# A change to a kernel

A Trainium2 kernel in raw Bass. Each change is traced through the code before it is run; then its result is given, and at the end why.

## The inputs

The reference program's inputs, by name, type and shape:

~~~text
x: float32 [64, 64, 128]
ctx_1024: float32 [64, 64, 128]
g_xattn: float32 [1]
g_ffn: float32 [1]
L0_xattn_ln1_g: float32 [128]
L0_xattn_ln1_b: float32 [128]
L0_xattn_ln2_g: float32 [128]
L0_xattn_ln2_b: float32 [128]
L0_xattn_Wq: float32 [128, 128]
L0_xattn_Wk: float32 [128, 128]
L0_xattn_Wv: float32 [128, 128]
L0_xattn_Wfc: float32 [128, 128]
L0_ffn_Wg: float32 [128, 8]
L0_ffn_Ws1: float32 [128, 256]
L0_ffn_Ws3: float32 [128, 256]
L0_ffn_Ws2: float32 [256, 128]
L0_ffn_We1: float32 [8, 128, 256]
L0_ffn_We3: float32 [8, 128, 256]
L0_ffn_We2: float32 [8, 256, 128]
~~~

## The kernel

This version passes the check below. Parts that the changes do not touch are left out, as marked.

~~~python
from contextlib import ExitStack
import concourse.bass as bass
from concourse import mybir
ALU = mybir.AluOpType
ACT = mybir.ActivationFunctionType
AX_X = mybir.AxisListType.X
F32 = mybir.dt.float32
F32R = mybir.dt.float32r
I32 = mybir.dt.int32
P = 128
EPS = 1e-5
def gated_attention_and_experts(nc, x, ctx_in, g_xattn, g_ffn, ln1_g, ln1_b, ln2_g, ln2_b,
                                wq, wk, wv, wfc, wg, ws1, ws3, ws2, we1, we3, we2, out, w_dram):
    B, L, D = x.shape
    E, _, F = we1.shape
    HEADS = 16
    HD = D // HEADS
    SCALE = float(HD) ** -0.5
    NT = B * L // P
    HG = HEADS // 2
    CG = HG * HD
    NE = E + 1
    FH = F // P
    CH = 4
    NC = NT // CH
    CT = CH * P
    UP = 2 * F
    EW = UP + FH * D
    WALL = NE * EW
    WSL = 2 * P
    SPLITS = WALL // WSL
    WS_FROM = NT - 1 - SPLITS
    T = B * L
    ROWS = CT
    SLOTS = (2 * T + E * (ROWS - 1)) // ROWS
    JMAX = T // ROWS
    DYN = SLOTS - E
    XROWS = (E - 1) * T + (DYN + 1) * ROWS
    XW = D + 2
    NOWHERE = 1000.0
    ZROWS = 8
    YROWS = 2 * T + SLOTS * ROWS
    XALL = -(-XROWS // (P * ZROWS)) * P * ZROWS
    WBUF = 3
    RING = 6
    XBUF = 4
    SHARED = NC
    BEFORE = 6
    UNITS = SHARED + SLOTS
    GROUPS = [(0, 8), (8, 16), (16, 24), (24, 28), (28, 32)]
    NG = len(GROUPS)
    VW = 2 * HD + 2
    NHP = HEADS // 2
    assert B % 2 == 0 and L == 64 and D == P and WALL % WSL == 0 and 0 < WS_FROM < 6 and T % ROWS == 0 and NT == 32
    xt = x.rearrange("(t b) l d -> (b l) t d", b=2)
    ct = ctx_in.rearrange("(t b) l d -> (b l) t d", b=2)
    ot = out.rearrange("(t b) l d -> (b l) t d", b=2)
    xs = nc.dram_tensor("expert_rows", (XALL, XW), F32).ap()
    ys = nc.dram_tensor("token_sums", (YROWS, D), F32).ap()
    with ExitStack() as stack:
        def sb(name, shape, dt=F32):
            return stack.enter_context(nc.sbuf_tensor(name, shape, dt))
        def sem(name):
            return stack.enter_context(nc.semaphore(name))
# ... lines 65 to 79 left out
        gate3 = sb("gate3", [P, 1])
        ident = sb("ident", [P, P])
        head_ab = sb("head_ab", [P, 2, HG])
        head_mask = sb("head_mask", [P, HG])
# ... lines 84 to 86 left out
        var_x = sb("var_x", [P, 1])
        var_b_eps = sb("var_b_eps", [P, 2])
        rstd_b = sb("rstd_b", [P, 2, 2])
        scale_in = sb("scale_in", [P, 2, 2])
        minus_half = sb("minus_half", [P, 2])
        eps = sb("eps", [P, 2])
        norm = sb("norm", [P, 2, 2, D])
        sT = sb("sT", [P, 2, D])
        tT = sb("tT", [P, 2, D])
        k_st = sb("k_st", [P, 2, 2, L])
        k_mask = sb("k_mask", [P, 2, 2, HG, L])
        qT = sb("qT", [P, 2, P])
        v_mov = sb("v_mov", [P, 2, NHP, 2, VW])
        row_max = sb("row_max", [P, 2, HEADS])
        prob = sb("prob", [P, 2, HEADS, L])
        probT = sb("probT", [P, 2, NHP, P])
        inv_sum = sb("inv_sum", [P, NHP, 2])
        attn = sb("attn", [P, 2, D])
        attnT = sb("attnT", [P, 2, D])
        stats2 = sb("stats2", [P, 6])
        mv2 = sb("mv2", [P, 2, 2])
        xT_f32 = sb("xT_f32", [P, 2, D])
        order = sb("order", [P, E])
        top1 = sb("top1", [P, NT])
        top2 = sb("top2", [P, NT])
        rank = sb("rank", [P, NT])
        share = sb("share", [P, NT])
        GT = max(z - a for a, z in GROUPS)
        gate_tmp = sb("gate_tmp", [P, 5, GT * E])
        chosen = sb("chosen", [P, E * GT])
# ... lines 117 to 126 left out
        earlier = sb("earlier", [P, E, E])
# ... lines 128 to 146 left out
        yrows = prob[:, :, :, :].rearrange("p b h k -> p (b h k)")[:, FH * CT:2 * FH * CT].rearrange("p (m q) -> p m q", m=2)
        act_g = probT[:, :, :, :].rearrange("p b h q -> p (b h q)")[:, 0:FH * CT].rearrange("p (f q) -> p f q", f=FH)
        yT = k_mask[:, :, :, :, :].rearrange("p b s h k -> p (b s h k)")[:, 0:2 * CT].rearrange("p (m q) -> p m q", m=2)
        xrows = c_sb[:, 0:XBUF * CH, :].rearrange("p (m k) d -> p m k d", m=XBUF)
# ... lines 151 to 153 left out
        h_lo = sb("h_lo", [P, 2, FH, CT], F32R)
        def by_tile(v):
            return v.rearrange("p (t e) -> p t e", e=E)
        ps = stack.enter_context(nc.psum_tensor("ps", [P, 8, 512], F32))
        p_in = ps[:, 0, 0:2 * D].rearrange("p (a d) -> p a d", a=2)
        p_x2 = ps[:, 0, 2 * D:3 * D]
        p_x2_turn = ps[:, 6, 0:D]
        p_x2_late = ps[:, 7, 0:D]
        p_q = ps[:, 1, 0:P]
        p_v = ps[:, 1, 256:256 + 2 * CG].rearrange("p (a h d) -> p a h d", a=2, d=HD)
        p_s = ps[:, 2:4, :].rearrange("p g (h k) -> p (g h) k", k=L)
        p_pT = ps[:, 4:6, :]
        p_o = ps[:, 6, 0:NHP * 2 * VW].rearrange("p (h b v) -> p h b v", h=NHP, b=2)
        p_out = ps[:, 7, 0:D]
        p_k = ps[:, 7, D:D + P]
        p_rank = ps[:, 7, 2 * D:2 * D + P]
        p_totals = ps[:, 7, 2 * D + 64:2 * D + 64 + E]
        p_logit = ps[:, 7, 2 * D:2 * D + NT * E].rearrange("p (t e) -> p t e", e=E)
        x_in = [sem(f"x_in{i}") for i in range(4)]
        c_in = [sem(f"c_in{i}") for i in range(4)]
        w_in = sem("w_in")
        small_in = sem("small_in")
        w_slice_in = [sem(f"w_slice_in{i}") for i in range(RING)]
        out_done = sem("out_done")
        ident_zero = sem("ident_zero")
        consts_ready = sem("consts_ready")
        mask_step = sem("mask_step")
        mask_ready = sem("mask_ready")
        v_static = sem("v_static")
        gate_ready = sem("gate_ready")
        stats_done = sem("stats_done")
# ... lines 185 to 194 left out
        k_out = sem("k_out")
        q_out = sem("q_out")
        v_out = sem("v_out")
        k_masked = sem("k_masked")
        s_ready = sem("s_ready")
        max_done = sem("max_done")
        s_shifted = sem("s_shifted")
        exp_done = sem("exp_done")
        prob_turned = sem("prob_turned")
        probT_done = sem("probT_done")
        o_ready = sem("o_ready")
        inv_done = sem("inv_done")
        attn_ready = sem("attn_ready")
        attn_turned = sem("attn_turned")
        attnT_ready = sem("attnT_ready")
        fc_ready = sem("fc_ready")
        x2_ready = sem("x2_ready")
        stats2_done = sem("stats2_done")
        aggr2_done = sem("aggr2_done")
        xT_f32_ready = sem("xT_f32_ready")
        xn2_ready = sem("xn2_ready")
        xn2_turned = sem("xn2_turned")
        xT_lo_ready = sem("xT_lo_ready")
        w_hi_ready = sem("w_hi_ready")
        w_split = sem("w_split")
        logits_ready = sem("logits_ready")
        gate_exp = sem("gate_exp")
# ... lines 222 to 233 left out
        ranked = sem("ranked")
# ... lines 235 to 255 left out
        FIRST, LAST = -3, NT + 5
        def attention_steps(step, first, unit):
            for t in range(FIRST, LAST + 1):
                step(t, t % 2)
                if t == NT:
                    first()
                if NT < t < LAST:
                    unit(t - NT - 1)
        EARLY = LAST - NT - 1
        def expert_units(unit):
            for n in range(EARLY, UNITS):
                unit(n)
        def within(i):
            return not isinstance(i, int) or 0 <= i < NT
        def reused(i, n=2):
            return not isinstance(i, int) or i >= n
        def up_bank(f, which):
            return 2 * (1 - f) + which
        def slot_of(n):
            return n - BEFORE if BEFORE <= n < BEFORE + SLOTS else None
        def chunk_of(n):
            return n if n < BEFORE else n - SLOTS
        def w_of(n, low):
            s = slot_of(n)
            if s is not None and s >= E:
                return (wbuf_lo if low else wbuf_hi)[:, (s - E) % WBUF, :]
            e = E if s is None else s
            return (w_lo if low else w_hi)[:, e * EW:(e + 1) * EW]
        def w_up(n, low, which, f):
            at = which * F + f * P
            return w_of(n, low)[:, at:at + P]
        def w_down(n, low, f):
            at = UP + f * D
            return w_of(n, low)[:, at:at + D]
        def x_chunk(n):
            return chunk_of(n) if slot_of(n) is None else slot_of(n) % 2
        def xT_tile(t, i):
            flat = t[:, :, :].rearrange("p c t -> p (c t)")
            return flat[:, i * P:(i + 1) * P] if isinstance(i, int) else flat[:, bass.ts(i, P)]
        def splits(t):
            return not isinstance(t, int) or WS_FROM <= t < WS_FROM + SPLITS
        def w_slice(t):
            t = t - WS_FROM
            return slice(t * WSL, (t + 1) * WSL) if isinstance(t, int) else bass.ts(t, WSL)
        GATE_STEP = [14, 22, 30, 34, None]
        COUNT_STEP = [16, 24, 32, 36, None]
        RANK_STEP = [17, 25, 33, 37, None]
        TAIL_UNIT = 4
        TURN_FROM = 1
        def turned_in(n):
            if n == BEFORE - 1:
                return [BEFORE, BEFORE + 1]
            return [n + 2] if n >= BEFORE and slot_of(n + 2) is not None else []
        def scatter_tiles(t):
            if 18 <= t < NT:
                return range(t - 18, t - 17)
            return {NT: [14], NT + 1: [15], NT + 2: [16, 17], NT + 3: [18, 19], NT + 4: [20, 21],
                    NT + 5: [22, 23]}.get(t, [])
        def x2_bank(t):
            return p_x2 if t <= NT else p_x2_turn if t == NT + 1 else p_x2_late
        IN_FROM = [0, 4, 8, 20]
# ... lines 317 to 325 left out
            def load_slice(j):
                if j >= RING:
                    sp.wait_ge(w_split, j - RING + 1)
                e, part = divmod(j, 3)
                if part < 2:
                    src = ((we1, we3)[part][e] if e < E else (ws1, ws3)[part])
                    to = w_raw[:, j % RING, :]
                else:
                    src = (we2[e] if e < E else ws2).rearrange("(h f) d -> f h d", f=P)
                    to = w_raw[:, j % RING, :].rearrange("p (h d) -> p h d", h=FH)
                sp.dma_start(to, src).then_inc(w_slice_in[j % RING], 16)
            def clear_rows(n):
                sp.dma_start(blocks[n], zeros[:, :]).then_inc(rows_zero, 16)
# ... lines 339 to 346 left out
            def load_rows(s):
                at = s * T if s < E else sp.value_load(slot_row[0:1, s - E:s - E + 1], min_val=0, max_val=XROWS - ROWS)
                if s >= XBUF:
                    sp.wait_ge(rows_lo, s - XBUF + 1)
                rows = xs[at:at + ROWS, :] if s < E else xs[bass.ds(at, ROWS), :]
                sp.dma_start(xrows[:, s % XBUF, :, :].rearrange("p k d -> p (k d)"),
                             rows.rearrange("(p r) d -> p (r d)", p=P)).then_inc(xrows_in[s % XBUF], 16)
            def load_weights(s):
                b = (s - E) % WBUF
                e = sp.value_load(slot_w[0:1, s - E:s - E + 1], min_val=0, max_val=(E - 1) * EW)
                if s - E >= WBUF:
                    sp.wait_ge(y_ready, BEFORE + s - WBUF + 1)
                for to, of in ((wbuf_hi, w_hi), (wbuf_lo, w_lo)):
                    sp.dma_start(to[:, b, :].bitcast(F32), of[:, bass.ds(e, EW)].bitcast(F32)).then_inc(wbuf_in[b], 16)
# ... lines 361 to 386 left out
        def _(pool):
            pool.memset(ident[:, :], 0.0).then_inc(ident_zero, 1)
            pool.memset(head_ab[:, :, :], 1.0).then_inc(mask_step, 1)
            pool.wait_ge(ident_zero, 1)
# ... lines 391 to 393 left out
            pool.affine_select(out=head_ab[:, :, :], in_=head_ab[:, :, :], compare_op=ALU.is_ge, fill=0.0, base=0,
                               pattern=[[-CG, 2], [-HD, HG]], channel_multiplier=1).then_inc(mask_step, 1)
            pool.wait_ge(mask_step, 2)
            pool.affine_select(out=head_ab[:, :, :], in_=head_ab[:, :, :], compare_op=ALU.is_ge, fill=0.0,
                               base=HD - 1, pattern=[[CG, 2], [HD, HG]], channel_multiplier=-1).then_inc(mask_step, 1)
            pool.wait_ge(mask_step, 3)
            pool.tensor_tensor(head_mask[:, :], head_ab[:, 0, :], head_ab[:, 1, :], ALU.add).then_inc(mask_ready, 1)
            pool.wait_ge(mask_ready, 1)
            pool.iota(order[:, :], [[-1, E]], base=E, channel_multiplier=0,
                      allow_small_or_imprecise_dtypes=True).then_inc(consts_ready, 1)
            pool.memset(minus_half[:, :], -0.5)
            pool.memset(eps[:, :], EPS).then_inc(scale_step, 1)
            pool.wait_ge(scale_step, 1)
            SC = 6
            def tables():
# ... lines 409 to 411 left out
                pool.iota(c_sb[:, :, D].rearrange("p (c k) -> p c k", k=CH), [[CT, NC], [1, CH]], base=0,
                          channel_multiplier=CH, allow_small_or_imprecise_dtypes=True).then_inc(table_step, 1)
                pool.wait_ge(table_step, 1)
                pool.tensor_scalar(c_sb[:, :, D], c_sb[:, :, D], 1.0 / T, None, ALU.mult)
# ... lines 416 to 435 left out
            def scatter(i):
                pool.wait_ge(pos_ready, 1 + [i < z for _, z in GROUPS].index(True))
                if i == 0:
                    pool.wait_ge(rows_zero, 16 * (XALL // (P * ZROWS)))
                for k in range(2):
                    pool.indirect_dma_start(out=xs, out_offset=bass.IndirectOffsetOnAxis(pos[:, k, i:i + 1], 0),
                                            in_=c_sb[:, i, :], in_offset=None).then_inc(scattered, 16)
            def variance_late(i, b):
                pool.wait_ge(aggr2_done, i + 1)
                pool.tensor_tensor(var_b_eps[:, 1:2], mv2[:, b, 1:2], eps[:, 0:1], ALU.add).then_inc(var2_done, 1)
                pool.wait_ge(var2_done, i + 1)
            def scale_late(i, b):
                pool.wait_ge(xn2_ready, i - 1)
                pool.tensor_tensor(rstd_b[:, b, 1:2], var_b_eps[:, 1:2], minus_half[:, 1:2],
                                   ALU.pow).then_inc(tail_step, 1)
                pool.wait_ge(tail_step, i - (NT - 6) + 1)
            def step(t, b):
# ... lines 453 to 455 left out
                if within(i):
# ... lines 457 to 465 left out
                    pool.wait_ge(scale_step, at + 2)
                    pool.tensor_tensor(var_x[:, :], mv[:, b, 1, 1:2], one, ALU.mult).then_inc(scale_step, 1)
                    pool.wait_ge(scale_step, at + 3)
                    pool.tensor_tensor(var_x[:, :], var_x[:, :], one, ALU.mult).then_inc(scale_step, 1)
                    pool.wait_ge(scale_step, at + 4)
                    pool.tensor_tensor(var_b_eps[:, 0:1], var_x[:, :], eps[:, 0:1], ALU.add).then_inc(scale_step, 1)
                if within(i2) and not (isinstance(t, int) and t > NT):
                    variance_late(i2, b)
                if within(i):
# ... lines 475 to 480 left out
                    pool.wait_ge(scale_step, at + 6)
                    pool.tensor_tensor(one, rstd_b[:, b, 0:1], one, ALU.mult).then_inc(scale_ready, 1)
                    pool.wait_ge(scale_ready, i + 1)
                elif within(i2) and t <= NT:
                    scale_late(i2, b)
                i = t + 1
                if within(i):
# ... lines 488 to 491 left out
                    pool.tensor_tensor(k_mask[:, m, :, :, :],
                                       k_st[:, m, :, :].unsqueeze(2).broadcast_to(shape),
                                       head_mask[:, :].unsqueeze(1).unsqueeze(3).broadcast_to(shape),
                                       ALU.mult).then_inc(k_masked, 1)
                i = t - 5
                if within(i):
# ... lines 498 to 513 left out
            def scatter_sums(n):
                s = slot_of(n)
                pool.wait_ge(y_taken, n + 1)
                for k in range(CH):
                    pool.indirect_dma_start(out=ys, out_offset=bass.IndirectOffsetOnAxis(y_at[:, s, k:k + 1], 0),
                                            in_=yrows[:, s % 2, k * D:(k + 1) * D], in_offset=None).then_inc(
                                                ys_stored[s % 2], 16)
            def unit(n):
                if n == TAIL_UNIT:
                    for i in range(24, 28):
                        scatter(i)
                if n == TAIL_UNIT + 1:
                    for i in range(28, 32):
                        scatter(i)
                if n >= TURN_FROM and slot_of(n - 1) is not None:
                    scatter_sums(n - 1)
# ... lines 530 to 532 left out
        def _(act):
# ... lines 534 to 542 left out
            def gate_exponentials(g):
                t0, t1 = GROUPS[g]
                if g > 0:
                    act.wait_ge(pos_ready, g)
                act.wait_ge(logits_ready, t1)
                act.activation(by_tile(gate_tmp[:, 0, 0:(t1 - t0) * E]), p_logit[:, t0:t1, :], ACT.Exp,
                               scale=-1.0).then_inc(gate_exp, 1)
            def step(t, b):
                m = 1 - b
                i = t - 1
                if within(i):
                    act.wait_ge(s_shifted, i + 1)
                    act.activation(prob[:, m, :, :], prob[:, m, :, :], ACT.Exp, scale=SCALE).then_inc(exp_done, 1)
                if within(t):
                    if isinstance(t, int) and t == 0:
                        act.wait_ge(v_static, 2)
                    if reused(t):
                        act.wait_ge(o_ready, t - 1)
                    for s in range(2):
                        r = slice(L * s, L * s + L)
                        last = act.activation(v_mov[r, b, :, :, HD * s:HD * s + HD],
                                              p_v[r, :, :, :].rearrange("p a h d -> p h a d"), ACT.Copy)
                    last.then_inc(v_out, 1)
                i = t + 1
                if within(i):
                    act.wait_ge(norm_turned, i + 1)
                    if reused(i):
                        act.wait_ge(qv_ready, i - 1)
                    act.activation(sT[:, m, :], p_in[:, 0, :], ACT.Identity, bias=ln_sb[:, 1:2], scale=ln_sb[:, 0:1])
                    act.activation(tT[:, m, :], p_in[:, 1, :], ACT.Identity, bias=ln_sb[:, 3:4],
                                   scale=ln_sb[:, 2:3]).then_inc(sT_ready, 1)
                if within(t + 1):
                    act.wait_ge(k_ready, t + 2)
                if within(t - 2):
                    act.wait_ge(attn_turned, t - 1)
                if t in GATE_STEP:
                    gate_exponentials(GATE_STEP.index(t))
                i = t + 1
                if within(i):
                    if reused(i):
                        act.wait_ge(k_masked, i - 1)
                    act.activation(k_st[:, m, :, :].rearrange("p s k -> p (s k)"), p_k, ACT.Copy).then_inc(k_out, 1)
                i = t - 2
                if within(i):
                    if reused(i):
                        act.wait_ge(fc_ready, i - 1)
                    act.activation(attnT[:, b, :], p_out, ACT.Copy).then_inc(attnT_ready, 1)
                i = t - 1
                if within(i):
                    for half in range(2):
                        act.wait_ge(prob_turned, i * 2 + half + 1)
                        if reused(i) and half == 0:
                            act.wait_ge(o_ready, i - 1)
                        pairs = slice(half * NHP // 2, (half + 1) * NHP // 2)
                        act.activation(probT[:, m, pairs, :].rearrange("p h q -> p (h q)"), p_pT[:, half, :],
                                       ACT.Copy).then_inc(probT_done, 1)
                i = t + 1
                if within(i):
                    act.wait_ge(qv_ready, i + 1)
                    if reused(i):
                        act.wait_ge(s_ready, i - 1)
                    act.activation(qT[:, m, :], p_q, ACT.Copy).then_inc(q_out, 1)
                i = t - 5
                if within(i):
                    act.wait_ge(xn2_turned, i + 1)
                    act.activation(xT_tile(xT_hi, i), x2_bank(t), ACT.Copy)
                    if reused(i):
                        act.wait_ge(xT_lo_ready, i - 1)
                        act.wait_ge(logits_ready, i - 1)
                    act.activation(xT_f32[:, m, :], x2_bank(t), ACT.Copy).then_inc(xT_f32_ready, 1)
                if splits(t):
                    s = w_slice(t)
                    ring = (t - WS_FROM) % RING
                    act.wait_ge(w_slice_in[ring], 16 * ((t - WS_FROM) // RING + 1))
                    act.activation(w_hi[:, s], w_raw[:, ring, :], ACT.Copy).then_inc(w_hi_ready, 1)
            def silu(n):
                for f in range(FH):
                    act.wait_ge(g_ready, n * FH + f + 1)
                    if n > 0:
                        act.wait_ge(h_done, (n - 1) * FH + f + 1)
                    else:
                        act.wait_ge(o_ready, NT)
                    act.activation(act_g[:, f, :], ps[:, up_bank(f, 0), :], ACT.Silu).then_inc(silu_done, 1)
            def high(n):
                for f in range(FH):
                    act.wait_ge(h_done, n * FH + f + 1)
                    if n >= 2:
                        act.wait_ge(y_ready, n - 1)
                    act.activation(h_hi[:, n % 2, f, :], h[:, f, :], ACT.Copy).then_inc(h_hi_done, 1)
            def high_rows(n):
                act.wait_ge(rows_turned, slot_of(n) + 1)
                act.wait_ge(g_ready, (x_chunk(n) + 1 if slot_of(n) < 2 else n - 1) * FH)
                act.activation(xT_hi[:, x_chunk(n), :], ps[:, 7, :], ACT.Copy).then_inc(rows_hi, 1)
            def take_sums(n):
                act.wait_ge(y_ready, n + 1)
                if n >= 2:
                    act.wait_ge(y_turned, n - 1)
                act.activation(yT[:, n % 2, :], ps[:, 4 + n % 2, :], ACT.Copy).then_inc(yT_ready, 1)
            def unit(n):
                if n == 0:
# ... lines 643 to 658 left out
            def scale_sums():
                for c in range(NC):
                    act.wait_ge(got[c], 16 * 2)
                    if c == 0:
                        act.wait_ge(shares_ready, 1)
                    for i in range(c * CH, (c + 1) * CH):
                        last = act.activation(got1[:, i, :], got1[:, i, :], ACT.Copy, scale=top1[:, i:i + 1])
                    last.then_inc(scaled, 1)
            attention_steps(step, lambda: silu(0), unit)
            expert_units(unit)
            scale_sums()
        @block.vector
        def _(dve):
            dve.memset(v_mov[:, :, :, :, :], 0.0).then_inc(v_static, 1)
            dve.wait_ge(v_static, 1)
            dve.memset(v_mov[0:L, :, :, :, 2 * HD:2 * HD + 1], 1.0)
            dve.memset(v_mov[L:P, :, :, :, 2 * HD + 1:2 * HD + 2], 1.0).then_inc(v_static, 1)
            count = [0]
            def then(instruction):
                count[0] += 1
                instruction.then_inc(route, 1)
                dve.wait_ge(route, count[0])
            def routing(g, part):
                t0, t1 = GROUPS[g]
                tiles, m = slice(t0, t1), t1 - t0
                full = [P, m, E]
                gt, gt2, pick1, pick2, key = (by_tile(gate_tmp[:, k, 0:m * E]) for k in range(5))
                late = order[:, :].unsqueeze(1).broadcast_to(full)
                def spread(v):
                    return v.unsqueeze(2).broadcast_to(full)
                def turned(v):
                    return v[:, 0:E * m].rearrange("p (e t) -> p t e", e=E)
                def pick(scores, top, picked):
                    then(dve.tensor_tensor(key, scores, spread(top), ALU.is_equal))
                    then(dve.tensor_tensor(key, key, late, ALU.mult))
                    then(dve.tensor_reduce(rank[:, tiles], key, AX_X, ALU.max))
                    then(dve.tensor_tensor(picked, key, spread(rank[:, tiles]), ALU.is_equal))
                if part == 0:
                    if g == 0:
                        then(dve.tensor_scalar(gate3[:, :], gate[:, 1:2], 1.0 / 3.0, None, ALU.mult))
                        dve.wait_ge(tables_ready, 1)
                        dve.wait_ge(consts_ready, 2)
                    dve.wait_ge(gate_exp, g + 1)
                    then(dve.tensor_scalar(gt, gt, 1.0, None, ALU.add))
                    then(dve.reciprocal(gt, gt))
                    then(dve.tensor_reduce(top1[:, tiles], gt, AX_X, ALU.max))
                if part == 1:
                    pick(gt, top1[:, tiles], pick1)
                if part == 2:
                    dve.tensor_scalar(c_sb[:, tiles, D + 1], rank[:, tiles], -1.0, float(E + 1), ALU.mult, ALU.add)
                    then(dve.scalar_tensor_tensor(out=gt2, in0=pick1, scalar=-4.0, in1=gt, op0=ALU.mult, op1=ALU.add))
                    then(dve.tensor_reduce(top2[:, tiles], gt2, AX_X, ALU.max))
                if part == 3:
                    pick(gt2, top2[:, tiles], pick2)
                if part == 4:
# ... lines 714 to 716 left out
                    then(dve.tensor_tensor_scan(out=so_far[:, 0:E * m], data0=begins[m][:, :],
                                                data1=chosen[:, 0:E * m], initial=0.0, op0=ALU.mult, op1=ALU.add))
                    sums = so_far[:, 0:E * m].rearrange("p (e t) -> p e t", e=E)[:, :, m - 1]
                    dve.tensor_tensor(carry[:, g + 1, :], carry[:, g, :], sums, ALU.add).then_inc(counted, 1)
# ... lines 721 to 735 left out
            def shares():
                then(dve.tensor_tensor(share[:, :], top1[:, :], top2[:, :], ALU.add))
                then(dve.reciprocal(share[:, :], share[:, :]))
                then(dve.tensor_scalar(share[:, :], share[:, :], gate3[:, 0:1], None, ALU.mult))
                dve.tensor_tensor(top1[:, :], top1[:, :], share[:, :], ALU.mult)
                dve.tensor_tensor(top2[:, :], top2[:, :], share[:, :], ALU.mult).then_inc(shares_ready, 1)
            def slot_table():
                def over(v, shape, axis):
                    return v.unsqueeze(axis).broadcast_to(shape)
# ... lines 745 to 758 left out
                then(dve.tensor_tensor(slot_at[:, :], slot_at[:, :], slot_c[:, :], ALU.subtract))
                dve.tensor_scalar(slot_row[:, :], slot_at[:, :], float(ROWS), None, ALU.mult).then_inc(slots_ready, 1)
            def normalise(i, b):
                if within(i):
                    dve.wait_ge(scale_ready, i + 1)
                    if reused(i):
                        dve.wait_ge(norm_turned, i - 1)
                    dve.tensor_scalar(norm[:, b, 0, :], c_sb[:, i, 0:D], mv[:, b, 0, 0:1], scale_in[:, b, 0:1],
                                      ALU.subtract, ALU.mult)
                    dve.tensor_scalar(norm[:, b, 1, :], x_sb[:, i, :], mv[:, b, 1, 0:1], scale_in[:, b, 1:2],
                                      ALU.subtract, ALU.mult).then_inc(norm_ready, 1)
            def step(t, b):
                m = 1 - b
# ... lines 772 to 813 left out
                if within(i):
# ... lines 815 to 818 left out
                    dve.tensor_scalar(c_sb[:, i, 0:D], x_sb[:, i, :], mv2[:, b, 0:1], rstd_b[:, b, 1:2], ALU.subtract,
                                      ALU.mult).then_inc(xn2_ready, 1)
                i = t - 2
                if within(i):
                    dve.wait_ge(fc_ready, i + 1)
                if t in RANK_STEP:
                    places(RANK_STEP.index(t))
                if within(i):
                    if isinstance(i, int) and i == 0:
                        dve.wait_ge(gate_ready, 1)
                    dve.scalar_tensor_tensor(out=x_sb[:, i, :], in0=p_out, scalar=gate[:, 0:1], in1=x_sb[:, i, :],
                                             op0=ALU.mult, op1=ALU.add).then_inc(x2_ready, 1)
                if within(t - 3):
                    dve.wait_ge(stats2_done, t - 2)
                    if reused(t - 3):
                        dve.wait_ge(xn2_ready, t - 4)
                if within(t + 3):
                    dve.wait_ge(stats_done, t + 4)
                i = t - 1
                if within(i):
                    dve.wait_ge(o_ready, i + 1)
                    for s in range(2):
                        r = slice(L * s, L * s + L)
                        last = dve.reciprocal(inv_sum[r, :, :], p_o[r, :, s, 2 * HD:VW])
                    last.then_inc(inv_done, 1)
                if within(t - 3):
                    dve.bn_aggr(mv2[:, m, :], stats2[:, :]).then_inc(aggr2_done, 1)
                if within(t + 3):
                    dve.bn_aggr(mv[:, m, 0, :], stats[:, 0, :])
                    dve.bn_aggr(mv[:, m, 1, :], stats[:, 1, :]).then_inc(aggr_done, 1)
                if within(i):
                    dve.wait_ge(inv_done, i + 1)
                    if reused(i):
                        dve.wait_ge(attn_turned, i - 1)
                    for s in range(2):
                        r = slice(L * s, L * s + L)
                        last = dve.tensor_tensor(
                            attn[r, m, :].rearrange("p (h s d) -> p h s d", s=2, d=HD),
                            p_o[r, :, s, 0:2 * HD].rearrange("p h (s d) -> p h s d", s=2),
                            inv_sum[r, :, :].unsqueeze(3).broadcast_to([L, NHP, 2, HD]), ALU.mult)
                    last.then_inc(attn_ready, 1)
            def hidden(n):
                for f in range(FH):
                    dve.wait_ge(u_ready, n * FH + f + 1)
                    dve.wait_ge(silu_done, n * FH + f + 1)
                    if n > 0:
                        dve.wait_ge(low_done, (n - 1) * FH + f + 1)
                    dve.tensor_tensor(h[:, f, :], ps[:, up_bank(f, 1), :], act_g[:, f, :], ALU.mult).then_inc(h_done, 1)
                for f in range(FH):
                    dve.wait_ge(h_hi_done, n * FH + f + 1)
                    if n >= 2:
                        dve.wait_ge(y_ready, n - 1)
                    dve.tensor_tensor(h_lo[:, n % 2, f, :], h[:, f, :], h_hi[:, n % 2, f, :].bitcast(F32),
                                      ALU.subtract).then_inc(low_done, 1)
            def low_rows(n):
# ... lines 874 to 882 left out
                c = x_chunk(n)
                dve.tensor_tensor(xT_lo[:, c, :], ps[:, 7, :], xT_hi[:, c, :].bitcast(F32), ALU.subtract)
                dve.wait_ge(second_found, s + 1)
                dve.scalar_tensor_tensor(out=y_at[:, s, :], in0=second[:, s % 2, :], scalar=float(T),
                                         in1=nowhere[:, s, :], op0=ALU.mult, op1=ALU.min).then_inc(rows_lo, 1)
            def add_sums(n):
                dve.wait_ge(y_turned, n + 1)
                s = slot_of(n)
                if s is None:
                    c = chunk_of(n)
                    to = x_sb[:, c * CH:(c + 1) * CH, :].rearrange("p t d -> p (t d)")
                    dve.scalar_tensor_tensor(out=to, in0=ps[:, 6, :], scalar=gate3[:, 0:1], in1=to, op0=ALU.mult,
                                             op1=ALU.add).then_inc(y_taken, 1)
                else:
                    if s >= 2:
                        dve.wait_ge(ys_stored[s % 2], 64 * (s // 2))
                    dve.tensor_copy(yrows[:, s % 2, :], ps[:, 6, :]).then_inc(y_taken, 1)
            def unit(n):
                if n == TAIL_UNIT:
# ... lines 902 to 916 left out
            def combine():
                for c in range(NC):
# ... lines 919 to 921 left out
                    for i in range(c * CH, (c + 1) * CH):
                        last = dve.scalar_tensor_tensor(out=x_sb[:, i, :], in0=got2[:, i, :], scalar=top2[:, i:i + 1],
                                                        in1=x_sb[:, i, :], op0=ALU.mult, op1=ALU.add)
                    last.then_inc(first_added, 1)
                    dve.wait_ge(first_added, c + 1)
                    dve.wait_ge(scaled, c + 1)
# ... lines 928 to 934 left out
        def _(pe):
            pe.wait_ge(consts_ready, 1)
            pe.wait_ge(w_in, 64)
            def count_before(g):
                t0, t1 = GROUPS[g]
                m = (t1 - t0) * E
                pe.wait_ge(counted, g + 1)
                pe.matmul(p_rank[:, 0:m], not_before[:, :], chosen[:, 0:m], start=True, stop=False)
                pe.matmul(p_rank[:, 0:m], ones[:, :], so_far[:, 0:m], start=False, stop=False)
                pe.matmul(p_rank[:, 0:m].rearrange("p (e t) -> p e t", e=E), ones[:, :],
                          carry[:, g, :].unsqueeze(2).broadcast_to([P, E, t1 - t0]), start=False,
                          stop=True).then_inc(ranked, 1)
            def step(t, b):
                m = 1 - b
# ... lines 949 to 954 left out
                if within(t):
                    pe.wait_ge(q_out, t + 1)
                    pe.wait_ge(k_masked, t + 1)
                    if reused(t, 1):
                        pe.wait_ge(s_shifted, t)
                if within(i):
                    if within(t - 6):
                        pe.wait_ge(xT_f32_ready, t - 5)
                    if reused(i, 1):
                        pe.wait_ge(sT_ready, i)
                    pe.wait_ge(norm_ready, i + 1)
                    pe.transpose(p_in[:, 0, :], norm[:, m, 0, :], ident[:, :])
                    pe.transpose(p_in[:, 1, :], norm[:, m, 1, :], ident[:, :]).then_inc(norm_turned, 1)
                if within(t):
                    for g in range(2):
                        for s in range(2):
                            c = slice(CG * g, CG * g + CG)
                            o = slice(L * s, L * s + L)
                            last = pe.matmul(ps[o, 2 + g, :], qT[c, b, o],
                                             k_mask[c, b, s, :, :].rearrange("p h k -> p (h k)"), start=True, stop=True)
                    last.then_inc(s_ready, 1)
                if within(t - 3) or within(t - 6):
                    pe.wait_ge(x2_ready, min(t - 2, NT) if isinstance(t, int) else t - 2)
                i = t - 6
                if within(i):
                    pe.wait_ge(xT_f32_ready, i + 1)
                    if t > NT and t in GATE_STEP:
                        pe.wait_ge(gate_exp, GATE_STEP.index(t) + 1)
                    pe.matmul(p_logit[:, i, :], xT_f32[:, b, :], wg_raw[:, :], start=True,
                              stop=True).then_inc(logits_ready, 1)
                i = t + 1
                if within(i):
                    pe.wait_ge(sT_ready, i + 1)
                    if reused(i, 1):
                        pe.wait_ge(k_out, i)
                    pe.matmul(p_k, wk_sb[:, :], sT[:, m, :], start=True, stop=True).then_inc(k_ready, 1)
                if t in RANK_STEP:
                    count_before(RANK_STEP.index(t))
                i = t - 2
                if within(i):
                    pe.wait_ge(attn_ready, i + 1)
                    pe.transpose(p_out, attn[:, b, :], ident[:, :]).then_inc(attn_turned, 1)
                i = t - 1
                if within(i):
                    pe.wait_ge(exp_done, i + 1)
                    flat = prob[:, m, :, :].rearrange("p h k -> p (h k)")
                    for half in range(2):
                        if reused(i, 1):
                            pe.wait_ge(probT_done, i * 2 - 1 + half)
                        for hp in range(half * NHP // 2, (half + 1) * NHP // 2):
                            last = pe.transpose(ps[:, 4 + half, (hp % 4) * P:(hp % 4 + 1) * P],
                                                flat[:, hp * P:(hp + 1) * P], ident[:, :])
                        last.then_inc(prob_turned, 1)
                i = t + 1
                if within(i):
                    if reused(i, 1):
                        pe.wait_ge(v_out, i)
                    pe.matmul(p_q, wq_sb[:, :], tT[:, m, :], start=True, stop=True)
                    for s in range(2):
                        for o in range(2):
                            last = pe.matmul(p_v[L * o:L * o + L, s, :, :], sT[:, m, L * s:L * s + L],
                                             wv_sb[:, :].rearrange("p (h o d) -> p o h d", o=2, d=HD)[:, o, :, :],
                                             start=True, stop=True)
                    last.then_inc(qv_ready, 1)
                i = t - 2
                if within(i):
                    pe.wait_ge(attnT_ready, i + 1)
                    if within(t + 1):
                        pe.wait_ge(k_out, t + 2)
                    pe.matmul(p_out, attnT[:, b, :], wfc_sb[:, :], start=True, stop=True).then_inc(fc_ready, 1)
                i = t - 5
                if within(i):
                    pe.wait_ge(xn2_ready, i + 1)
                    if not within(t + 1) and reused(i, 1):
                        pe.wait_ge(xT_f32_ready, i)
                    if isinstance(t, int) and t == NT + 1:
                        pe.wait_ge(attn_ready, NT)
                    pe.transpose(x2_bank(t), c_sb[:, i, 0:D], ident[:, :]).then_inc(xn2_turned, 1)
                i = t - 1
                if within(i):
                    pe.wait_ge(v_out, i + 1)
                    pe.wait_ge(probT_done, i * 2 + 2)
                    if reused(i, 1):
                        pe.wait_ge(attn_ready, i)
                    for hp in range(NHP):
                        last = pe.matmul(p_o[:, hp, :, :].rearrange("p b v -> p (b v)"), probT[:, m, hp, :],
                                         v_mov[:, m, hp, :, :].rearrange("p b v -> p (b v)"), start=True, stop=True)
                    last.then_inc(o_ready, 1)
            def up_half(n, f):
                c = x_chunk(n)
                for which, done in ((1, u_ready), (0, g_ready)):
                    if n > 0:
                        pe.wait_ge(h_done if which else silu_done, (n - 1) * FH + f + 1)
                    o = ps[:, up_bank(f, which), :]
                    pe.matmul(o, w_up(n, False, which, f), xT_hi[:, c, :], start=True, stop=False)
                    pe.matmul(o, w_up(n, False, which, f), xT_lo[:, c, :], start=False, stop=False)
                    pe.matmul(o, w_up(n, True, which, f), xT_hi[:, c, :], start=False, stop=True).then_inc(done, 1)
            def up(n):
                s = slot_of(n)
                if s is None:
                    pe.wait_ge(xT_lo_ready, (chunk_of(n) + 1) * CH)
                else:
                    pe.wait_ge(rows_lo, s + 1)
                    if s >= E:
                        pe.wait_ge(wbuf_in[(s - E) % WBUF], 32 * ((s - E) // WBUF + 1))
                for f in range(FH):
                    up_half(n, f)
            def down(n):
                m = n % 2
                for f in range(FH):
                    pe.wait_ge(low_done, n * FH + f + 1)
                    if f == 0 and n >= 2:
                        pe.wait_ge(yT_ready, n - 1)
                    o = ps[:, 4 + m, :]
                    hi = h_hi[:, m, f, :]
                    pe.matmul(o, w_down(n, False, f), hi, start=f == 0, stop=False)
                    pe.matmul(o, w_down(n, True, f), hi, start=False, stop=False)
                    last = pe.matmul(o, w_down(n, False, f), h_lo[:, m, f, :], start=False, stop=f == FH - 1)
                last.then_inc(y_ready, 1)
            def turn_rows(n):
                s = slot_of(n)
                pe.wait_ge(xrows_in[s % XBUF], 16 * (s // XBUF + 1))
                if s > 0:
                    pe.wait_ge(rows_lo, s)
                else:
                    pe.wait_ge(slots_ready, 1)
                for k in range(CH):
                    last = pe.transpose(ps[:, 7, k * P:(k + 1) * P], xrows[:, s % XBUF, k, 0:D], ident[:, :])
                last.then_inc(rows_turned, 1)
            def turn_sums(n):
                pe.wait_ge(yT_ready, n + 1)
                if n == 0:
                    pe.wait_ge(xT_f32_ready, NT - 3)
                else:
                    pe.wait_ge(y_taken, n)
                for k in range(CH):
                    last = pe.transpose(ps[:, 6, k * P:(k + 1) * P], yT[:, n % 2, k * P:(k + 1) * P], ident[:, :])
                last.then_inc(y_turned, 1)
            def first():
                pe.wait_ge(xT_f32_ready, NT - 4)
                up_half(0, 1)
            def unit(n):
                if n == TAIL_UNIT + 1:
                    pe.wait_ge(gate_exp, NG)
                    pe.wait_ge(counted, NG)
                    pe.matmul(p_totals, ones[:, :], carry[:, NG, :], start=True, stop=True).then_inc(totals_ready, 1)
                    count_before(NG - 1)
                if n == BEFORE - 1:
# ... lines 1103 to 1115 left out
_INS = ['x', 'ctx_1024', 'g_xattn', 'g_ffn', 'L0_xattn_ln1_g', 'L0_xattn_ln1_b', 'L0_xattn_ln2_g', 'L0_xattn_ln2_b',
        'L0_xattn_Wq', 'L0_xattn_Wk', 'L0_xattn_Wv', 'L0_xattn_Wfc', 'L0_ffn_Wg', 'L0_ffn_Ws1', 'L0_ffn_Ws3',
        'L0_ffn_Ws2', 'L0_ffn_We1', 'L0_ffn_We3', 'L0_ffn_We2']
_OUTS = [((64, 64, 128), 'float32')]
def kernel(**inputs):
# ... lines 1121 to 1126 left out
    for name in _INS:
        a = _np.ascontiguousarray(inputs[name])
        arrays[f"in_{name}_dram"] = a
        args.append(nc.dram_tensor(f"in_{name}_dram", a.shape, _mybir.dt.from_np(a.dtype), kind="ExternalInput").ap())
    for i, (shape, dtype) in enumerate(_OUTS):
        dt = _mybir.dt.from_np(_np.dtype(dtype))
        args.append(nc.dram_tensor(f"out_{i}_dram", shape, dt, kind="ExternalOutput").ap())
    args.append(nc.dram_tensor("routing_weights", (32, 8, 128), _mybir.dt.float32).ap())
# ... lines 1135 to 1139 left out
~~~

## The check

Each version is built for the chip and then run in the instruction-level simulator with its race detector on. The run must end, and the outputs must be finite and agree with the reference within bounds. A version can fail by a data race, a semaphore race, a deadlock, NaN or inf, wrong values, a read of memory that it has not written, or a refusal by the build. The simulator fills memory that was never written with NaN and refuses most reads of bytes that still belong to an earlier tile.

## Change 1, to the kernel above

~~~diff
--- before.py
+++ after.py
@@ -49,7 +49,8 @@
     UNITS = SHARED + SLOTS
     GROUPS = [(0, 8), (8, 16), (16, 24), (24, 28), (28, 32)]
     NG = len(GROUPS)
-    VW = 2 * HD + 2
+    QW = 4 * HD
+    QT = D // QW
     NHP = HEADS // 2
     assert B % 2 == 0 and L == 64 and D == P and WALL % WSL == 0 and 0 < WS_FROM < 6 and T % ROWS == 0 and NT == 32
     xt = x.rearrange("(t b) l d -> (b l) t d", b=2)
@@ -96,12 +97,12 @@
         k_st = sb("k_st", [P, 2, 2, L])
         k_mask = sb("k_mask", [P, 2, 2, HG, L])
         qT = sb("qT", [P, 2, P])
-        v_mov = sb("v_mov", [P, 2, NHP, 2, VW])
+        v_st = sb("v_st", [P, 2, 2, QT, 3, 2 * HD])
+        head_ones = sb("head_ones", [P, 3, 2 * HD])
         row_max = sb("row_max", [P, 2, HEADS])
         prob = sb("prob", [P, 2, HEADS, L])
         probT = sb("probT", [P, 2, NHP, P])
-        inv_sum = sb("inv_sum", [P, NHP, 2])
-        attn = sb("attn", [P, 2, D])
+        inv_sum = sb("inv_sum", [P, P])
         attnT = sb("attnT", [P, 2, D])
         stats2 = sb("stats2", [P, 6])
         mv2 = sb("mv2", [P, 2, 2])
@@ -163,7 +164,8 @@
         p_v = ps[:, 1, 256:256 + 2 * CG].rearrange("p (a h d) -> p a h d", a=2, d=HD)
         p_s = ps[:, 2:4, :].rearrange("p g (h k) -> p (g h) k", k=L)
         p_pT = ps[:, 4:6, :]
-        p_o = ps[:, 6, 0:NHP * 2 * VW].rearrange("p (h b v) -> p h b v", h=NHP, b=2)
+        p_oT = ps[:, 6, 0:P]
+        p_sumT = ps[:, 4, 0:P]
         p_out = ps[:, 7, 0:D]
         p_k = ps[:, 7, D:D + P]
         p_rank = ps[:, 7, 2 * D:2 * D + P]
@@ -205,8 +207,7 @@
         o_ready = sem("o_ready")
         inv_done = sem("inv_done")
         attn_ready = sem("attn_ready")
-        attn_turned = sem("attn_turned")
-        attnT_ready = sem("attnT_ready")
+        sums_ready = sem("sums_ready")
         fc_ready = sem("fc_ready")
         x2_ready = sem("x2_ready")
         stats2_done = sem("stats2_done")
@@ -560,8 +561,8 @@
                         act.wait_ge(o_ready, t - 1)
                     for s in range(2):
                         r = slice(L * s, L * s + L)
-                        last = act.activation(v_mov[r, b, :, :, HD * s:HD * s + HD],
-                                              p_v[r, :, :, :].rearrange("p a h d -> p h a d"), ACT.Copy)
+                        last = act.activation(v_st[r, b, :, :, 0:3:2, HD * s:HD * s + HD].rearrange("p a j u d -> p (a j) u d"),
+                                              p_v[r, :, :, :].rearrange("p a (j u) d -> p (a j) u d", u=2), ACT.Copy)
                     last.then_inc(v_out, 1)
                 i = t + 1
                 if within(i):
@@ -573,8 +574,6 @@
                                    scale=ln_sb[:, 2:3]).then_inc(sT_ready, 1)
                 if within(t + 1):
                     act.wait_ge(k_ready, t + 2)
-                if within(t - 2):
-                    act.wait_ge(attn_turned, t - 1)
                 if t in GATE_STEP:
                     gate_exponentials(GATE_STEP.index(t))
                 i = t + 1
@@ -582,11 +581,6 @@
                     if reused(i):
                         act.wait_ge(k_masked, i - 1)
                     act.activation(k_st[:, m, :, :].rearrange("p s k -> p (s k)"), p_k, ACT.Copy).then_inc(k_out, 1)
-                i = t - 2
-                if within(i):
-                    if reused(i):
-                        act.wait_ge(fc_ready, i - 1)
-                    act.activation(attnT[:, b, :], p_out, ACT.Copy).then_inc(attnT_ready, 1)
                 i = t - 1
                 if within(i):
                     for half in range(2):
@@ -669,10 +663,12 @@
             scale_sums()
         @block.vector
         def _(dve):
-            dve.memset(v_mov[:, :, :, :, :], 0.0).then_inc(v_static, 1)
+            dve.memset(v_st[:, :, :, :, :, :], 0.0)
+            dve.memset(head_ones[:, :, :], 0.0).then_inc(v_static, 1)
             dve.wait_ge(v_static, 1)
-            dve.memset(v_mov[0:L, :, :, :, 2 * HD:2 * HD + 1], 1.0)
-            dve.memset(v_mov[L:P, :, :, :, 2 * HD + 1:2 * HD + 2], 1.0).then_inc(v_static, 1)
+            for s in range(2):
+                last = dve.memset(head_ones[L * s:L * s + L, 0:3:2, HD * s:HD * s + HD], 1.0)
+            last.then_inc(v_static, 1)
             count = [0]
             def then(instruction):
                 count[0] += 1
@@ -836,11 +832,8 @@
                     dve.wait_ge(stats_done, t + 4)
                 i = t - 1
                 if within(i):
-                    dve.wait_ge(o_ready, i + 1)
-                    for s in range(2):
-                        r = slice(L * s, L * s + L)
-                        last = dve.reciprocal(inv_sum[r, :, :], p_o[r, :, s, 2 * HD:VW])
-                    last.then_inc(inv_done, 1)
+                    dve.wait_ge(sums_ready, i + 1)
+                    dve.reciprocal(inv_sum[:, :], p_sumT).then_inc(inv_done, 1)
                 if within(t - 3):
                     dve.bn_aggr(mv2[:, m, :], stats2[:, :]).then_inc(aggr2_done, 1)
                 if within(t + 3):
@@ -848,15 +841,10 @@
                     dve.bn_aggr(mv[:, m, 1, :], stats[:, 1, :]).then_inc(aggr_done, 1)
                 if within(i):
                     dve.wait_ge(inv_done, i + 1)
+                    dve.wait_ge(o_ready, i + 1)
                     if reused(i):
-                        dve.wait_ge(attn_turned, i - 1)
-                    for s in range(2):
-                        r = slice(L * s, L * s + L)
-                        last = dve.tensor_tensor(
-                            attn[r, m, :].rearrange("p (h s d) -> p h s d", s=2, d=HD),
-                            p_o[r, :, s, 0:2 * HD].rearrange("p h (s d) -> p h s d", s=2),
-                            inv_sum[r, :, :].unsqueeze(3).broadcast_to([L, NHP, 2, HD]), ALU.mult)
-                    last.then_inc(attn_ready, 1)
+                        dve.wait_ge(fc_ready, i - 1)
+                    dve.tensor_tensor(attnT[:, m, :], p_oT, inv_sum[:, :], ALU.mult).then_inc(attn_ready, 1)
             def hidden(n):
                 for f in range(FH):
                     dve.wait_ge(u_ready, n * FH + f + 1)
@@ -990,10 +978,6 @@
                     pe.matmul(p_k, wk_sb[:, :], sT[:, m, :], start=True, stop=True).then_inc(k_ready, 1)
                 if t in RANK_STEP:
                     count_before(RANK_STEP.index(t))
-                i = t - 2
-                if within(i):
-                    pe.wait_ge(attn_ready, i + 1)
-                    pe.transpose(p_out, attn[:, b, :], ident[:, :]).then_inc(attn_turned, 1)
                 i = t - 1
                 if within(i):
                     pe.wait_ge(exp_done, i + 1)
@@ -1001,6 +985,8 @@
                     for half in range(2):
                         if reused(i, 1):
                             pe.wait_ge(probT_done, i * 2 - 1 + half)
+                            if half == 0:
+                                pe.wait_ge(inv_done, i)
                         for hp in range(half * NHP // 2, (half + 1) * NHP // 2):
                             last = pe.transpose(ps[:, 4 + half, (hp % 4) * P:(hp % 4 + 1) * P],
                                                 flat[:, hp * P:(hp + 1) * P], ident[:, :])
@@ -1018,7 +1004,7 @@
                     last.then_inc(qv_ready, 1)
                 i = t - 2
                 if within(i):
-                    pe.wait_ge(attnT_ready, i + 1)
+                    pe.wait_ge(attn_ready, i + 1)
                     if within(t + 1):
                         pe.wait_ge(k_out, t + 2)
                     pe.matmul(p_out, attnT[:, b, :], wfc_sb[:, :], start=True, stop=True).then_inc(fc_ready, 1)
@@ -1036,9 +1022,19 @@
                     pe.wait_ge(probT_done, i * 2 + 2)
                     if reused(i, 1):
                         pe.wait_ge(attn_ready, i)
-                    for hp in range(NHP):
-                        last = pe.matmul(p_o[:, hp, :, :].rearrange("p b v -> p (b v)"), probT[:, m, hp, :],
-                                         v_mov[:, m, hp, :, :].rearrange("p b v -> p (b v)"), start=True, stop=True)
+                    for u in range(2):
+                        for j in range(QT):
+                            last = pe.matmul(p_sumT[QW * j:QW * j + QW, :],
+                                             head_ones[:, u:u + 2, :].rearrange("p k d -> p (k d)"),
+                                             probT[:, m, 2 * j + u, :], start=u == 0, stop=u == 1)
+                    last.then_inc(sums_ready, 1)
+                    for a in range(2):
+                        q = slice(L * a, L * a + L)
+                        for u in range(2):
+                            for j in range(QT):
+                                last = pe.matmul(p_oT[QW * j:QW * j + QW, q],
+                                                 v_st[:, m, a, j, u:u + 2, :].rearrange("p k d -> p (k d)"),
+                                                 probT[:, m, 2 * j + u, q], start=u == 0, stop=u == 1)
                     last.then_inc(o_ready, 1)
             def up_half(n, f):
                 c = x_chunk(n)
~~~

### Trace

1. The hunks, in order.
 - Constants: `VW` goes. `QW = 4 * HD` = 32 and `QT = D // QW` = 4 arrive (HD = 8, CG = 64, NHP = 8).
 - SBUF: `v_mov` becomes `v_st` [P,2,2,4,3,16] and `head_ones` [P,3,16] is added. `inv_sum` becomes [P,128] and `attn` goes.
 - PSUM: `p_o` becomes `p_oT` (bank 6, columns 0-127). `p_sumT` is new (bank 4, columns 0-127).
 - Semaphores: `attn_turned` and `attnT_ready` go, `sums_ready` is new.
 - ACT: V is copied into `v_st`. The `attn_turned` wait and the `attnT` copy go.
 - DVE: new memsets, a reciprocal of `p_sumT`, and one multiply into `attnT`.
 - PE: the transpose of `attn` goes, and the probability transposes gain an `inv_done` wait. The fc matmul now waits on `attn_ready`. Sum and V matmuls are written per quad.

2. V layout. `p_v[L*o:..., s, :, :]` holds, on partitions of head parity o, the keys of batch s with 8 pairs × 8 values. ACT's destination `v_st[r, b, :, :, 0:3:2, HD*s:HD*s+HD]` has shape [64,2,4,2,8]. Its strides are a = 192 and j = 48, and 4·48 = 192, so `(a j)` merges. In the source, a = 64 and j = 16, and 4·16 = 64, so that merges too. Both sides are [64,8,2,8], with pair 2j+u in slot 0 or 2. Slot 1 and the other parity's eight columns stay zero from the memset. The layout closes.

3. Do the quad matmuls give the right rows? For u=0, slots 0 and 1 put pair 2j in rows 0-15 of the quad and add zero to rows 16-31. For u=1, slots 1 and 2 do the reverse. Row 32j+16u+8s+d is head 2(2j+u)+s, value d, which is the D order the removed `(h s d)` view gave. `head_ones` sums 64 keys of parity s and repeats the sum over eight rows. With j=3, u=1 the last rows are 112-127. Values agree, and the batch split by q matches `v_st[:, m, a, ...]`.

4. Does one start erase another group? The four j outputs start at partitions 0, 32, 64 and 96. The Trainium skill's PSUM page says a first matmul clears bits in the bank × quadrants it writes. The order u=0 for all j, then u=1, is safe because each j owns a quadrant. In `p_oT`, the a=1 start clears the bank's bits after the a=0 sums are complete and leaves the data. Closed.

5. First writes. `v_st` and slot 1 of `head_ones` are zeroed, `v_static` reaches 1, the ones follow, and it reaches 2. ACT waits for 2 at t=0 before its first V copy. PE reaches `head_ones` only after `pe.wait_ge(v_out, 1)`, hence after 2. The unsignalled `v_st` memset precedes the signalled one on the same FIFO engine.

6. Bank 4. PE writes `p_sumT` after `probT_done` ≥ 2i+2, so ACT has finished reading the bank. DVE reads after `sums_ready` ≥ i+1. The next tile's transposes wait for `inv_done` ≥ i. For tile 1 that is inv_done 1, for tile 16 it is 16, and for tile 31 it is 31. `down(0)` writes bank 4 after `low_done`, which DVE raises after its last reciprocal. Closed.

7. Bank 6 and `attnT`. The next V matmuls wait for `attn_ready` ≥ i. The transpose into bank 6 at t=33 waits for `attn_ready` ≥ 32. DVE writes `attnT[:, m, :]` after fc_ready ≥ i-1, so tile i-2 has been consumed. PE reads half b one step later, which is the same parity. The multiply has one PSUM input, which is legal. Could the new waits close a cycle? PE step t needs inv_done t-1 from DVE step t-1, which needs fc of tile t-3 and sums of tile t-2, both issued in PE step t-1. No cycle appears.

8. Bank 7, `p_out`. The fc matmul of tile t-2 overwrites `p_out` after `x2_ready` ≥ t-2, so tile t-3 has been read. It also waits for `k_out` ≥ t+2, so ACT's read of `p_k` in the same bank is over. Ordinary steps close on those waits.

9. Which other bank 7 accesses did the removed ACT wait order? Formerly ACT ran `wait_ge(k_ready, t + 2)`, then `wait_ge(attn_turned, t - 1)`, then the copy of `p_k`. PE ran the `p_k` matmul, then `count_before` when `t in RANK_STEP`, then the transpose that raised `attn_turned`. The Trainium skill's TensorE page says matmuls complete in program order, so the old wait put the rank matmuls before ACT's read.

10. Now take t=17. PE writes `p_k` for tile 18 and raises `k_ready` to 19. Next comes `count_before(0)`: `pe.wait_ge(counted, 1)`, then three matmuls into `p_rank`, bank 7, columns 256-319, all partitions. ACT, after `k_ready` ≥ 19, reads `p_k`, bank 7, columns 128-255, all partitions, and only afterwards raises `k_out` to 19. PE's next wait on that value is the fc wait, which stands after the rank matmuls. ACT waits for nothing the rank matmuls raise; its wait `k_masked` ≥ i-1 concerns an older tile. So neither direction is ordered.

11. Could `counted` order it from the other side? It would have to follow ACT's copy of tile 18. The printed routing lines show no wait on `k_out` or `k_masked`. The call site lies in left-out lines of `step`, and COUNT_STEP 16 puts counting a step earlier. At DVE step 17 the printed `fc_ready` ≥ 16 wait already depends on PE passing `count_before`. Nothing printed closes it. At t=25, `count_before(1)` against the copy of tile 26 repeats it. At t=33 and t=37 no `p_k` copy exists.

12. Are disjoint columns enough? The Trainium skill's PSUM page says a TensorE write and a ScalarE read in the same bank and quadrant collide even at disjoint columns. The bytes do not overlap, but the bank does.

13. The other readers close. At t=14, `gate_exponentials(0)` reads `p_logit` after `k_ready` ≥ 16. PE's next bank 7 write, the fc, waits for `k_out` ≥ 16, raised behind it on ACT. `places` runs after `fc_ready`, hence after the copy.

14. The arithmetic, start flags, buffer reuse and waits of the new dataflow look sound. The fault that remains is a lost bank order: ACT's `p_k` copy against `count_before` at t=17 and t=25. The forecast is a PSUM bank conflict, reported as a race. The doubt left is an ordering in left-out lines.

Verdict before the run: it fails with a data race (chance of passing: 14 in 100).

### Result

The version failed with a data race.

~~~text
PsumBankConflict: PSUM bank conflict (core 0): Activation READ(ps) and the earlier PE WRITE(ps) both use PSUM bank 7, partitions 0-31, and nothing orders them: the earlier instruction is PE instruction #773 and engine Activation is only synchronized with PE instructions through #770.
Prior Instruction I-6697 :  PE Matmult out=[dt.float32@ps_set+3840:[[4096, 128], [1, 64]]] in=[dt.float32@carry_set:[[48, 128], [1, 8], [0, 8]], dt.float32@ones_set:[[128, 128], [1, 128]]] start_tensor_calc=False stop_tensor_calc=True tile_size=(128, 128) tile_position=(0, 0)  update:S[ranked]++1
Current Instruction I-2559 : ACT Activation wait:S[k_masked]>=17 out=[dt.float32@k_st_set:[[256, 128], [1, 128]]] in=[dt.float32@ps_set+3712:[[4096, 128], [1, 128]], 0, 1, 0] func=ActivationFunctionType.Copy  update:S[k_out]++1
~~~

## Trying a fix

Steps 9 to 12 found this fault. `ps_set+3840` is bank 7, column 256, the last `count_before(0)` matmul; `ps_set+3712` is column 128, the `p_k` copy, whose `k_masked` wait of 17 places it at t=17. The removed `attn_turned` wait ordered them. PE must wait for that copy's `k_out` before `count_before`.

~~~diff
--- before.py
+++ after.py
@@ -978,4 +978,6 @@
                     pe.matmul(p_k, wk_sb[:, :], sT[:, m, :], start=True, stop=True).then_inc(k_ready, 1)
                 if t in RANK_STEP:
+                    if within(t + 1):
+                        pe.wait_ge(k_out, t + 2)
                     count_before(RANK_STEP.index(t))
                 i = t - 1
~~~

At t=17 and t=25 PE now waits for `k_out` 19 and 27, so the copy ends before the rank matmuls begin. At t=33 no copy exists. The copy needs `k_ready` from the matmul just before and printed values from earlier PE work, so no cycle appears. The other readers of bank 7 stay ordered through `fc_ready` and `x2_ready`. The remaining risk is a hidden conflict or a wrong value in left-out lines, since the run stopped at the first fault. Chance of passing: 86 in 100.

The patched version passed the check.

The pass confirms the forecast: the patch cures the fault at t=17, though no chip ran it, and no run tested the t=25 wait alone. PE can no longer run ahead to `count_before` during the copy; the later fc wait for the same `k_out` count is redundant at those two steps. "The other readers of bank 7 stay ordered through `fc_ready` and `x2_ready`" is too wide: at t=14 the `p_logit` read is ordered by `k_out`.

## Why change 1 failed

The deciding rule, from the Trainium skill's PSUM page, is that a TensorE write and a ScalarE read may not overlap in one bank and quadrant, even at disjoint columns. Before the change, `act.wait_ge(attn_turned, t - 1)` stood before the copy. The page reports `PSUM_COLLISION` and mostly wrong data for colliding readers, so a chip would be harmed whenever the two overlap in time (not run).

The trace in hindsight. The forecast was right, and steps 9, 10 and 12 decided it; they hold. Step 11 rested partly on left-out `step` and `routing` lines; the failing run settles that nothing there orders the pair at t=17. That run did not reach the repeat at t=25, where the patched version waits too. Step 6 relied on left-out lines for when `low_done` rises, and step 7 found no cycle; the passing run supports both, since the patch leaves those waits alone and its added wait brought no deadlock.

To carry over. When a change deletes a cross-engine wait together with its producer, list every instruction the producer followed on its queue, and check that each one is still ordered against every later access by the waiting engine to the same bytes or, even at disjoint columns, to the same PSUM bank and quadrant.
